# A change to a kernel

A Trainium2 kernel in Tile for eight cores. Each change is traced through the code before it is run; then its result is given, and at the end why.

## The reference

~~~python
import numpy as np
import jax
import jax.numpy as jnp
def _softmax(x, axis=-1):
    return jax.nn.softmax(x, axis=axis)
def _gelu(x):
    return jax.nn.gelu(x, approximate=True)
def _silu(x):
    return jax.nn.silu(x)
def _sigmoid(x):
    return jax.nn.sigmoid(x)
def _layernorm(x, axis=-1, eps=1e-05):
    m = jnp.mean(x, axis=axis, keepdims=True)
    v = jnp.var(x, axis=axis, keepdims=True)
    return (x - m) / jnp.sqrt(v + eps)
def _scatter_add(tgt, idx, src, axis=0):
    return tgt.at[idx].add(src)
def _segment_sum(src, seg, n):
    return jax.ops.segment_sum(src, seg, n)
kernel_name = 'mk_seq_postln_d1_jaxref_r8_12b81b'
def setup_float32(seed: int=0):
    np.random.seed(seed)
    _w = jnp.asarray
    def _L0_attn_setup():
        import jax, jax.numpy as jnp
        import numpy as np
        _J6 = jnp.array([[0, 0, 0, 0, 0, 1], [0, 0, 0, 0, -1, 0], [0, 0, 0, 1, 0, 0], [0, 0, 1, 0, 0, 0], [0, -1, 0, 0, 0, 0], [1, 0, 0, 0, 0, 0]], dtype=jnp.float32)
        _PAIRS = [(0, 1), (0, 2), (0, 3), (1, 2), (1, 3), (2, 3)]
        _H = 16
        _SCALE = 6.0 ** (-0.5)
        def _plucker_lines(p1, p2):
            parts = [p1[..., i] * p2[..., j] - p1[..., j] * p2[..., i] for i, j in _PAIRS]
            lines = jnp.stack(parts, axis=-1)
            n = jnp.linalg.norm(lines, axis=-1, keepdims=True)
            return lines / jnp.maximum(n, 1e-12)
        key = jax.random.key(0)
        ks = jax.random.split(key, 9)
        B, T, D, H = (2, 256, 128, _H)
        std = 0.02
        return {'x': jax.random.normal(ks[0], (B, T, D), jnp.float32), 'W1_q': jax.random.normal(ks[1], (4 * H, 2 * D), jnp.float32) * std, 'W2_q': jax.random.normal(ks[2], (4 * H, 2 * D), jnp.float32) * std, 'W1_k': jax.random.normal(ks[3], (4 * H, D), jnp.float32) * std, 'W2_k': jax.random.normal(ks[4], (4 * H, D), jnp.float32) * std, 'Wv': jax.random.normal(ks[5], (D, D), jnp.float32) * std, 'bv': jnp.zeros((D,), jnp.float32), 'Wo': jax.random.normal(ks[6], (D, D), jnp.float32) * std, 'bo': jnp.zeros((D,), jnp.float32)}
    _L0_attn_in = _L0_attn_setup()
    def _L0_ffn_setup():
        import jax, jax.numpy as jnp
        import numpy as np
        B, S, H, I, E_ROUTED, TOP_K = (8, 256, 128, 256, 8, 2)
        def _expert(x, Wg, Wu, Wd):
            return jax.nn.silu(x @ Wg.T) * (x @ Wu.T) @ Wd.T
        key = jax.random.key(0)
        ks = jax.random.split(key, 9)
        s = 0.02
        return {'x': jax.random.normal(ks[0], (B, S, H), dtype=jnp.float32), 'Wg_s': jax.random.normal(ks[1], (I, H), dtype=jnp.float32) * s, 'Wu_s': jax.random.normal(ks[2], (I, H), dtype=jnp.float32) * s, 'Wd_s': jax.random.normal(ks[3], (H, I), dtype=jnp.float32) * s, 'Wg': jax.random.normal(ks[4], (E_ROUTED, I, H), dtype=jnp.float32) * s, 'Wu': jax.random.normal(ks[5], (E_ROUTED, I, H), dtype=jnp.float32) * s, 'Wd': jax.random.normal(ks[6], (E_ROUTED, H, I), dtype=jnp.float32) * s, 'Wr': jax.random.normal(ks[7], (E_ROUTED, H), dtype=jnp.float32) * s, 'rb': jnp.zeros((E_ROUTED,), dtype=jnp.float32)}
    _L0_ffn_in = _L0_ffn_setup()
    _d = {'L0_attn_x': _L0_attn_in['x'], 'L0_attn_W1_q': _L0_attn_in['W1_q'], 'L0_attn_W2_q': _L0_attn_in['W2_q'], 'L0_attn_W1_k': _L0_attn_in['W1_k'], 'L0_attn_W2_k': _L0_attn_in['W2_k'], 'L0_attn_Wv': _L0_attn_in['Wv'], 'L0_attn_bv': _L0_attn_in['bv'], 'L0_attn_Wo': _L0_attn_in['Wo'], 'L0_attn_bo': _L0_attn_in['bo'], 'L0_ffn_Wg_s': _L0_ffn_in['Wg_s'], 'L0_ffn_Wu_s': _L0_ffn_in['Wu_s'], 'L0_ffn_Wd_s': _L0_ffn_in['Wd_s'], 'L0_ffn_Wg': _L0_ffn_in['Wg'], 'L0_ffn_Wu': _L0_ffn_in['Wu'], 'L0_ffn_Wd': _L0_ffn_in['Wd'], 'L0_ffn_Wr': _L0_ffn_in['Wr'], 'L0_ffn_rb': _L0_ffn_in['rb']}
    _x0 = _d['L0_attn_x']
    _d['L0_attn_x'] = jax.random.normal(jax.random.fold_in(jax.random.key(0), 1), (16, 512, 128), dtype=_x0.dtype)
    del _x0
    return _d
def reference_float32(L0_attn_x, L0_attn_W1_q, L0_attn_W2_q, L0_attn_W1_k, L0_attn_W2_k, L0_attn_Wv, L0_attn_bv, L0_attn_Wo, L0_attn_bo, L0_ffn_Wg_s, L0_ffn_Wu_s, L0_ffn_Wd_s, L0_ffn_Wg, L0_ffn_Wu, L0_ffn_Wd, L0_ffn_Wr, L0_ffn_rb):
    def _L0_attn_ref(x, W1_q, W2_q, W1_k, W2_k, Wv, bv, Wo, bo):
        import jax, jax.numpy as jnp
        import numpy as np
        _J6 = jnp.array([[0, 0, 0, 0, 0, 1], [0, 0, 0, 0, -1, 0], [0, 0, 0, 1, 0, 0], [0, 0, 1, 0, 0, 0], [0, -1, 0, 0, 0, 0], [1, 0, 0, 0, 0, 0]], dtype=jnp.float32)
        _PAIRS = [(0, 1), (0, 2), (0, 3), (1, 2), (1, 3), (2, 3)]
        _H = 16
        _SCALE = 6.0 ** (-0.5)
        def _plucker_lines(p1, p2):
            parts = [p1[..., i] * p2[..., j] - p1[..., j] * p2[..., i] for i, j in _PAIRS]
            lines = jnp.stack(parts, axis=-1)
            n = jnp.linalg.norm(lines, axis=-1, keepdims=True)
            return lines / jnp.maximum(n, 1e-12)
        B, T, D = x.shape
        H = _H
        dh = D // H
        x_prev = jnp.pad(x[:, :-1, :], ((0, 0), (1, 0), (0, 0)))
        bg = jnp.concatenate([x, x_prev], axis=-1)
        q1 = (bg @ W1_q.T).reshape(B, T, H, 4)
        q2 = (bg @ W2_q.T).reshape(B, T, H, 4)
        k1 = (x @ W1_k.T).reshape(B, T, H, 4)
        k2 = (x @ W2_k.T).reshape(B, T, H, 4)
        q = _plucker_lines(q1, q2).transpose(0, 2, 1, 3)
        k = _plucker_lines(k1, k2).transpose(0, 2, 1, 3)
        Jk = k @ _J6.T
        logits = jnp.einsum('bhtc,bhsc->bhts', q, Jk) * _SCALE
        causal = jnp.tril(jnp.ones((T, T), dtype=bool))
        logits = jnp.where(causal[None, None], logits, -jnp.inf)
        attn = jax.nn.softmax(logits, axis=-1)
        v = (x @ Wv.T + bv).reshape(B, T, H, dh).transpose(0, 2, 1, 3)
        o = jnp.einsum('bhts,bhsd->bhtd', attn, v)
        o = o.transpose(0, 2, 1, 3).reshape(B, T, D)
        return o @ Wo.T + bo
    def _L0_ffn_ref(x, Wg_s, Wu_s, Wd_s, Wg, Wu, Wd, Wr, rb):
        import jax, jax.numpy as jnp
        import numpy as np
        B, S, H, I, E_ROUTED, TOP_K = (8, 256, 128, 256, 8, 2)
        def _expert(x, Wg, Wu, Wd):
            return jax.nn.silu(x @ Wg.T) * (x @ Wu.T) @ Wd.T
        shared = _expert(x, Wg_s, Wu_s, Wd_s)
        logits = jnp.einsum('bsh,eh->bse', x, Wr) + rb
        probs = jax.nn.sigmoid(logits)
        scores, idx = jax.lax.top_k(probs, TOP_K)
        cw = (jax.nn.one_hot(idx, E_ROUTED, dtype=x.dtype) * scores[..., None]).sum(-2)
        out = shared
        for e in range(E_ROUTED):
            out = out + cw[..., e:e + 1] * _expert(x, Wg[e], Wu[e], Wd[e])
        return out
    x = L0_attn_x
    x = _layernorm(x + _L0_attn_ref(x, L0_attn_W1_q, L0_attn_W2_q, L0_attn_W1_k, L0_attn_W2_k, L0_attn_Wv, L0_attn_bv, L0_attn_Wo, L0_attn_bo), axis=-1)
    x = _layernorm(x + _L0_ffn_ref(x, L0_ffn_Wg_s, L0_ffn_Wu_s, L0_ffn_Wd_s, L0_ffn_Wg, L0_ffn_Wu, L0_ffn_Wd, L0_ffn_Wr, L0_ffn_rb), axis=-1)
    return x
_drawn_inputs = setup_float32
def setup_float32(seed=0):
    import zlib
    import numpy as np
    out = dict(_drawn_inputs(seed))
    spreads = {'L0_attn_bv': (0.0, 0.352), 'L0_attn_bo': (0.0, 0.1), 'L0_ffn_rb': (0.0, 0.8)}
    factors = {'L0_attn_W1_q': 8.0,
     'L0_attn_W2_q': 8.0,
     'L0_attn_W1_k': 8.0,
     'L0_attn_W2_k': 8.0,
     'L0_attn_Wv': 8.0,
     'L0_ffn_Wg_s': 6.799,
     'L0_ffn_Wu_s': 6.698,
     'L0_ffn_Wd_s': 6.644,
     'L0_ffn_Wg': 8.0,
     'L0_ffn_Wu': 8.0,
     'L0_ffn_Wd': 8.0,
     'L0_ffn_Wr': 8.0}
    for name, (base, spread) in spreads.items():
        noise = np.random.default_rng([zlib.crc32(name.encode()), seed]).standard_normal(out[name].shape)
        drawn = base * np.exp(spread * noise) if base else spread * noise
        out[name] = jnp.asarray(drawn.astype(out[name].dtype))
    for name, factor in factors.items():
        out[name] = (out[name] * factor).astype(out[name].dtype)
    return out
def setup_inputs():
    return {k: jnp.asarray(v).astype(jnp.bfloat16) for k, v in setup_float32(0).items()}
def reference(**inputs):
    out = reference_float32(**{k: v.astype(jnp.float32) for k, v in inputs.items()})
    return jax.tree.map(lambda v: v.astype(jnp.bfloat16), out)
~~~

## The kernel

This version passes the check below.

~~~python
import concourse.bass as bass
import concourse.tile as tile
from concourse import mybir
from concourse.masks import make_identity
BF = mybir.dt.bfloat16
F16 = mybir.dt.float16
F32 = mybir.dt.float32
ALU = mybir.AluOpType
ACT = mybir.ActivationFunctionType
AX = mybir.AxisListType
SCALE = 6.0 ** -0.5
def input_shard_spec():
    return {"L0_attn_x": (("core_a", "core_b", "hbm"), None, None)}
def view(ap, off, dims):
    return bass.AP(ap.tensor, ap.offset + off, [list(ap.ap[0])] + [list(d) for d in dims])
def kernel(tc, ins, outs):
    nc = tc.nc
    out = outs[0]
    x = ins["L0_attn_x"]
    V, S, G, PE = nc.vector, nc.scalar, nc.gpsimd, nc.tensor
    NB, T, D, H, E = 2, 512, 128, 16, 8
    with (
        tc.sbuf_pool(name="const", bufs=1) as cp,
        tc.sbuf_pool(name="work", bufs=2) as wp,
        tc.sbuf_pool(name="work1", bufs=1) as w1,
        tc.sbuf_pool(name="pp", bufs=2) as pp,
        tc.sbuf_pool(name="ffn", bufs=4) as fp,
        tc.psum_pool(name="ps", bufs=5) as ps,
        tc.psum_pool(name="po", bufs=1) as po,
        tc.psum_pool(name="pm", bufs=2) as pm,
    ):
        xT = cp.tile([128, NB, 16 + T], BF, name="xT")
        wq = cp.tile([128, 256], BF, name="wq")
        wk = cp.tile([128, 128], BF, name="wk")
        wvT = cp.tile([128, 128], BF, name="wvT")
        woT = cp.tile([128, 128], BF, name="woT")
        wgT = cp.tile([128, 9, 2, 128], BF, name="wgT")
        wuT = cp.tile([128, 9, 2, 128], BF, name="wuT")
        wdT = cp.tile([128, 2, 9, 128], BF, name="wdT")
        wrb = cp.tile([8, 128], BF, name="wrb")
        rb_b = cp.tile([128, E], BF, name="rb_b")
        bo_r = cp.tile([1, D], BF, name="bo_r")
        one_r = cp.tile([1, 128], BF, name="one_r")
        bv_c = cp.tile([128, 1], BF, name="bv_c")
        def tr(dst, src):
            nc.sync.dma_start_transpose(out=dst, in_=src)
        tr(xT[:, 0, 16:16 + T], x[0])
        S.dma_start(out=wq[0:64], in_=ins["L0_attn_W1_q"][:, :])
        nc.sync.dma_start(out=wk[0:64], in_=ins["L0_attn_W1_k"][:, :])
        S.dma_start(out=wq[64:128], in_=ins["L0_attn_W2_q"][:, :])
        nc.sync.dma_start(out=wk[64:128], in_=ins["L0_attn_W2_k"][:, :])
        tr(wvT[:], ins["L0_attn_Wv"][:, :])
        tr(xT[:, 1, 16:16 + T], x[1])
        tr(woT[:], ins["L0_attn_Wo"][:, :])
        for nm, dst in (("Wu", wuT), ("Wg", wgT)):
            tr(dst[:, 0].rearrange("p a i -> p (a i)"), ins["L0_ffn_%s_s" % nm][:, :])
            tr(dst[:, 1:9].rearrange("p e a i -> p (e a i)"), ins["L0_ffn_" + nm][:].rearrange("e h d -> (e h) d"))
        tr(wdT[:, :, 0], ins["L0_ffn_Wd_s"][:, :])
        tr(wdT[:, :, 1:9].rearrange("p a e i -> p a (e i)"), ins["L0_ffn_Wd"][:].rearrange("e i h -> (e i) h"))
        S.preload_act_table_set("natural_log_exp_and_others")
        idb = cp.tile([128, 128], BF, name="idb")
        idh = cp.tile([128, 128], F16, name="idh")
        make_identity(nc, idb[:])
        make_identity(nc, idh[:])
        idf = cp.tile([128, 128], F32, name="idf")
        ones = cp.tile([128, 1], BF, name="ones")
        G.memset(ones[:], 1.0)
        G.memset(one_r[:], 1.0)
        I32 = mybir.dt.int32
        wrank = cp.tile([128, 4, E], I32, name="wrank")
        for e in range(E):
            G.memset(wrank[:, :, e], E - 1 - e)
        G.memset(xT[:, :, 0:16], 0.0)
        wqm = cp.tile([128, 2, 64], BF, name="wqm")
        wqp = cp.tile([128, 2, 64], BF, name="wqp")
        wkm = cp.tile([128, 2, 64], BF, name="wkm")
        pw = pm.tile([128, 3, 128], BF, name="w_ps", tag="m")
        PE.transpose(pw[:, 0], wq[:, 0:128], idb[:])
        PE.transpose(pw[:, 1], wq[:, 128:256], idb[:])
        PE.transpose(pw[:, 2], wk[:], idb[:])
        for w, dst in ((0, wqm), (1, wqp), (2, wkm)):
            for hf in range(2):
                (S.copy if w == 2 else V.tensor_copy)(
                    dst[:, hf].rearrange("p (k c h) -> p k c h", k=2, c=4),
                    pw[:, w].rearrange("p (k f h c) -> p k f c h", k=2, f=2, c=4)[:, :, hf])
        q_all = cp.tile([128, NB, 2, 4, 2, 128], F16, name="q_all")
        V.memset(q_all[:].bitcast(F32), 0.0)
        for b in range(NB):
            for hf in range(2):
                for w, v in ((0, -1.0), (1, 1.0)):
                    G.memset(q_all[:, b, hf, :, w, 0:64].rearrange("p i (h c) -> p i h c", c=8)[:, :, :, 6], v)
        hmask = cp.tile([128, 8], F32, name="hmask")
        G.memset(hmask[:], 1.0)
        G.affine_select(out=hmask[:], in_=hmask[:], pattern=[[-8, 8]], compare_op=ALU.is_ge, fill=0.0,
                        base=0, channel_multiplier=1)
        G.affine_select(out=hmask[:], in_=hmask[:], pattern=[[8, 8]], compare_op=ALU.is_ge, fill=0.0,
                        base=7, channel_multiplier=-1)
        G.dma_start(out=bv_c[:], in_=ins["L0_attn_bv"][:].rearrange("(p o) -> p o", o=1))
        G.dma_start(out=bo_r[:], in_=ins["L0_attn_bo"][:].rearrange("(o d) -> o d", o=1))
        G.dma_start(out=wrb[:], in_=ins["L0_ffn_Wr"][:, :])
        G.dma_start(out=rb_b[:], in_=ins["L0_ffn_rb"][:].partition_broadcast(128))
        vx = cp.tile([128, NB, H, 4, 9], F16, name="vx")
        G.memset(vx[:, :, :, :, 8], 1.0)
        qT = cp.tile([128, NB, 2, T], F16, name="qT")
        kms = cp.tile([128, 4, 8, T], F16, name="kms")
        for n in (1, 2, 3):
            G.memset(kms[:, n].bitcast(F32), 0.0)
        kM = {}
        n2_all = cp.tile([128, 4, 8, 8], F32, name="n2_all")
        rp_all = cp.tile([128, 4, 8, 8], F32, name="rp_all")
        flag = cp.tile([1, 1], mybir.dt.int32, name="flag")
        cws = cp.tile([128, NB, 4, E], F16, name="cws")
        xes = cp.tile([128, NB, E, T], F16, name="xes")
        o_sb = cp.tile([128, 4, NB, 2, 64], F16, name="o_sb")
        x2T = cp.tile([128, NB, T], F16, name="x2T")
        bv_f = cp.tile([128, 1], F32, name="bv_f")
        wrT = cp.tile([128, E], F32, name="wrT")
        def small_setup():
            V.tensor_copy(idf[:], idb[:])
            V.tensor_copy(bv_f[:], bv_c[:])
            pr = pm.tile([128, 1024], BF, name="m_ps", tag="m")
            PE.transpose(pr[:, 0:8], wrb[:], idb[0:8, 0:8])
            V.tensor_copy(wrT[:], pr[:, 0:8])
        def proj(dst, b, hf):
            for i in range(4):
                xi = xT[:, b, 16 + i * 128:16 + (i + 1) * 128]
                PE.matmul(dst[:, i, 0:64], lhsT=xi, rhs=wqm[:, hf], start=True, stop=False, skip_group_check=True)
                PE.matmul(dst[:, i, 0:64], lhsT=xT[:, b, 15 + i * 128:15 + (i + 1) * 128], rhs=wqp[:, hf],
                          start=False, stop=True, skip_group_check=True)
                PE.matmul(dst[:, i, 64:128], lhsT=xi, rhs=wkm[:, hf], start=True, stop=True, skip_group_check=True)
        def values(b):
            pj = pm.tile([128, 4, 128], F32, name="m_ps", tag="m")
            for i in range(4):
                PE.matmul(pj[:, i], lhsT=xT[:, b, 16 + i * 128:16 + (i + 1) * 128], rhs=wvT[:],
                          start=True, stop=True, skip_group_check=True)
            V.tensor_copy(vx[:, b, :, :, 0:8].rearrange("p h i d -> p i h d"), pj[:].rearrange("p i (h d) -> p i h d", d=8))
        def rsqrt(dst, v, n):
            h = wp.tile([128, n], mybir.dt.int32, name="nr_i%d" % n)
            t = wp.tile([128, n], F32, name="nr_t%d" % n)
            V.tensor_scalar(h[:], v.bitcast(mybir.dt.int32), 1, None, ALU.logical_shift_right)
            V.tensor_scalar(dst.bitcast(mybir.dt.int32), h[:], -1.0, float(0x5F3759DF), ALU.mult, ALU.add)
            for _ in range(2):
                V.tensor_tensor(t[:], dst, dst, ALU.mult)
                V.scalar_tensor_tensor(t[:], t[:], -0.5, v, ALU.mult, ALU.mult)
                V.scalar_tensor_tensor(dst, t[:], 1.5, dst, ALU.add, ALU.mult)
        def lines(b, hf):
            first = b == 0 and hf == 0
            pj = pm.tile([128, 4, 128], F32, name="m_ps", tag="m")[:]
            proj(pj, b, hf)
            t1 = w1.tile([128, 8, 6, 8], F32, name="t1", tag="ev%d" % max(0, 2 * b + hf - 1))
            t2 = wp.tile([128, 8, 6, 8], F32, name="t2")
            pr_sb = wp.tile([128, 4, 128], F32, name="pr_sb")
            (S.copy if b == 0 else V.tensor_copy)(pr_sb[:], pj)
            pr_ = pr_sb[:].rearrange("p i (w k c h) -> p (i w) k c h", w=2, k=2, c=4)
            idx = 0
            for i in range(3):
                n = 3 - i
                pi = pr_[:, :, 0, i:i + 1, :].broadcast_to([128, 8, n, 8])
                ri = pr_[:, :, 1, i:i + 1, :].broadcast_to([128, 8, n, 8])
                V.tensor_tensor(t1[:, :, idx:idx + n], pi, pr_[:, :, 1, i + 1:4, :], ALU.mult)
                V.tensor_tensor(t2[:, :, idx:idx + n], ri, pr_[:, :, 0, i + 1:4, :], ALU.mult)
                idx += n
            L = wp.tile([128, 8, 6, 8], F32, name="L")
            V.tensor_tensor(L[:], t1[:], t2[:], ALU.subtract)
            sq = wp.tile([128, 8, 6, 8], F32, name="sq")
            if first:
                S.square(sq[:], L[:])
            else:
                V.tensor_tensor(sq[:], L[:], L[:], ALU.mult)
            n2, rp = n2_all[:, 2 * b + hf], rp_all[:, 2 * b + hf]
            V.tensor_reduce(n2, sq[:].rearrange("p u c h -> p u h c"), AX.X, ALU.add)
            rm = wp.tile([128, 4, 8], F32, name="rm")
            if first:
                V.tensor_scalar(n2, n2, 1e-24, 65536.0, ALU.max, ALU.mult)
                S.activation(rp, n2, ACT.Ln)
                S.activation(rp, rp, ACT.Exp, scale=-0.5)
                V.tensor_scalar(rp, rp, 256.0, None, ALU.mult)
            else:
                V.tensor_scalar(n2, n2, 1e-24, None, ALU.max)
                rsqrt(rp.rearrange("p u h -> p (u h)"), n2.rearrange("p u h -> p (u h)"), 64)
            V.tensor_scalar(rm[:], rp.rearrange("p (i w) h -> p i w h", w=2)[:, :, 1], -1.0, None, ALU.mult)
            qv = q_all[:, b, hf, :, :, 0:64].rearrange("p i w (h c) -> p i w c h", c=8)
            Lv = L[:].rearrange("p (i w) c h -> p i w c h", w=2)
            rv = rp.rearrange("p (i w) h -> p i w h", w=2)
            V.tensor_tensor(qv[:, :, 0, 0:6], Lv[:, :, 0],
                            rv[:, :, 0].unsqueeze(2).broadcast_to([128, 4, 6, 8]), ALU.mult)
            for c0, st in ((0, 5), (2, 1), (1, 3)):
                rr = rm[:] if c0 == 1 else rv[:, :, 1]
                src = L[:].rearrange("p (i w) c h -> p i w c h", w=2)[:, :, 1, c0 + st::-st]
                V.tensor_tensor(qv[:, :, 1, 5 - c0 - st:6 - c0:st], src[:, :, 0:2],
                                rr.unsqueeze(2).broadcast_to([128, 4, 2, 8]), ALU.mult)
            if first:
                G.tensor_scalar(n2, n2, 1.0 / 65536.0, None, ALU.mult)
            yield
            km = kms[:, 2 * b + hf]
            kM[b, hf] = km
            pk = pm.tile([128, 512], F16, name="k_ps", tag="m")
            pq = pm.tile([128, 4, 128], F16, name="q_ps", tag="m")
            kT = wp.tile([128, 512], F16, name="kT")
            def ktr(i):
                PE.transpose(pk[:, i * 128:(i + 1) * 128], q_all[:, b, hf, i, 1], idh[:])
            ktr(0)
            for i in range(4) if first else ():
                PE.transpose(pq[:, i], q_all[:, b, hf, i, 0], idh[:])
            for i in range(1, 4):
                ktr(i)
            for i in () if first else range(4):
                PE.transpose(pq[:, i], q_all[:, b, hf, i, 0], idh[:])
            if first:
                S.copy(qT[:, b, hf], pq[:].rearrange("p i t -> p (i t)"))
                for c0, c1 in ((0, 128), (128, 512)):
                    V.tensor_copy(kT[:, c0:c1], pk[:, c0:c1])
                    for h in (0, 1):
                        V.tensor_scalar(km[:, h, c0:c1], kT[:, c0:c1], hmask[:, h:h + 1], None, ALU.mult)
                yield
                hs_ = (4, 5, 2, 3, 6, 7)
            else:
                with tc.high_priority(offset=1000):
                    V.tensor_copy(kT[:], pk[:])
                    for h in (4, 5, 2, 3, 6, 7) if b == 0 else (0, 1, 4, 5, 2, 3, 6, 7):
                        nc.sync.dma_start(out=km[8 * h:8 * h + 8, h], in_=kT[8 * h:8 * h + 8])
                    V.tensor_copy(qT[:, b, hf], pq[:].rearrange("p i t -> p (i t)"))
                    for h in (0, 1) if b == 0 else ():
                        V.tensor_scalar(km[:, h], kT[:], hmask[:, h:h + 1], None, ALU.mult)
                hs_ = ()
            for h in hs_:
                V.tensor_scalar(km[:, h], kT[:], hmask[:, h:h + 1], None, ALU.mult)
            yield
        last_exp = {}
        off = {0: 0, 1: 512, 3: 896, 2: 1024}
        units = [(b, gp, pr, k) for b in range(NB) for gp in range(2) for pr in range(2) for k in range(5)]
        banks, pts, oaccs = {}, {}, {}
        def emit_qk(n):
            b, gp, pr, k = units[n]
            def qk(dst, gi, hh, j):
                PE.matmul(dst, lhsT=kM[b, gp][:, gi * 4 + 2 * pr + hh, j * 128:(j + 1) * 128],
                          rhs=qT[:, b, gp, j * 128:T], start=True, stop=True, skip_group_check=True)
            st = [ps.tile([128, 512], F32, name="s_ps", tag="s") for _ in range(2)]
            for hh in range(2):
                if k == 4:
                    for gi in range(2):
                        qk(st[hh][:, 256 * gi:256 * gi + 256], gi, hh, 2)
                elif k % 2 == 0:
                    qk(st[hh][:], k // 2, hh, 0)
                else:
                    qk(st[hh][:, 0:384], k // 2, hh, 1)
                    qk(st[hh][:, 384:512], k // 2, hh, 3)
            banks[n] = st
        def emit_exp(n):
            b, gp, pr, k = units[n]
            if k == 0:
                pts[n // 5] = pp.tile([128, 2, 2, 1280], F16, name="p_t", tag="p%d" % pr)
            pt = pts[n // 5]
            st = banks.pop(n)
            for hh in range(2):
                if k == 4:
                    last_exp[b] = S.activation(pt[:, :, hh, 1024:1280], st[hh][:].rearrange("p (g c) -> p g c", g=2),
                                               ACT.Exp, scale=SCALE)
                else:
                    c = 512 * (k % 2)
                    S.activation(pt[:, k // 2, hh, c:c + 512], st[hh][:], ACT.Exp, scale=SCALE)
            if k == 4:
                blk, pat = pt[:, :, :, 1024:1152], [[0, 2], [0, 2], [1, 128]]
            elif k % 2 == 0:
                blk, pat = pt[:, k // 2, :, 0:128], [[0, 2], [1, 128]]
            else:
                blk = pt[:, k // 2, :, 512:1280].rearrange("p h (u c) -> p h u c", c=384)[:, :, :, 0:128]
                pat = [[0, 2], [0, 2], [1, 128]]
            G.affine_select(out=blk, in_=blk, pattern=pat, compare_op=ALU.is_ge,
                            fill=0.0, base=0, channel_multiplier=-1)
        def emit_av(grp, hd):
            b, gp, pr, _ = units[5 * grp]
            gi, hh = divmod(hd, 2)
            if pr == 0 and hd == 0:
                oaccs[b, gp] = po.tile([128, 4, 8 * 9], F32, name="o_acc", tag="o")
            oacc, pt = oaccs[b, gp], pts[grp]
            h8 = gi * 4 + 2 * pr + hh
            h = gp * 8 + h8
            for i in range(4):
                for j in range(i + 1):
                    o0 = off[j] + 128 * (i - j)
                    PE.matmul(oacc[:, i, h8 * 9:h8 * 9 + 9], lhsT=pt[:, gi, hh, o0:o0 + 128],
                              rhs=vx[:, b, h, j], start=(j == 0), stop=(j == i), skip_group_check=True)
            if pr == 1 and hd == 3:
                ov = oacc[:].rearrange("p i (h d) -> p i h d", d=9)
                rs = wp.tile([128, 4, 8], F32, name="rs")
                with tc.high_priority(offset=1000):
                    V.reciprocal(rs[:], ov[:, :, :, 8])
                    V.tensor_tensor(o_sb[:, :, b, gp].rearrange("p i (h d) -> p i h d", d=8),
                                    ov[:, :, :, 0:8], rs[:].unsqueeze(3).broadcast_to([128, 4, 8, 8]), ALU.mult)
        eps = cp.tile([128, 1], F32, name="eps")
        G.memset(eps[:], 1e-5)
        def layernorm(src, dst, n, act=False):
            st = wp.tile([128, n, 6], F32, name="st%d" % n)
            mv = wp.tile([128, n, 2], F32, name="mv%d" % n)
            for i in range(n):
                V.bn_stats(st[:, i], src[:, i])
            for i in range(n):
                V.bn_aggr(mv[:, i], st[:, i])
            rstd = wp.tile([128, n], F32, name="rstd%d" % n)
            if act:
                for _ in range(act):
                    yield
                S.activation(rstd[:], mv[:, :, 1], ACT.Ln, bias=eps[:, 0:1])
                S.activation(rstd[:], rstd[:], ACT.Exp, scale=-0.5)
            else:
                v = wp.tile([128, n], F32, name="var%d" % n)
                V.tensor_scalar(v[:], mv[:, :, 1], 1e-5, None, ALU.add)
                rsqrt(rstd[:], v[:], n)
            for i in range(n):
                V.tensor_scalar(dst[:, i], src[:, i], mv[:, i, 0:1], rstd[:, i:i + 1], ALU.subtract, ALU.mult)
        def post_attn(b, W):
            late = b == 1
            pt = pm.tile([128, 1024], F16, name="m_ps", tag="m")
            for i in range(4):
                PE.transpose(pt[:, i * 128:(i + 1) * 128], o_sb[:, i, b].rearrange("p f d -> p (f d)"), idh[:])
            oT = wp.tile([128, T], F16, name="oT")
            V.tensor_scalar(oT[:], pt[:, 0:T], bv_f[:, 0:1], None, ALU.add)
            for _ in range(W[0]):
                yield
            pa = pm.tile([128, 4, 128], F32, name="m_ps", tag="m")
            for i in range(4):
                PE.matmul(pa[:, i], lhsT=xT[:, b, 16 + i * 128:16 + (i + 1) * 128], rhs=idb[:], start=True, stop=False,
                          skip_group_check=True)
                PE.matmul(pa[:, i], lhsT=one_r[:], rhs=bo_r[:], start=False, stop=False, skip_group_check=True)
                PE.matmul(pa[:, i], lhsT=oT[:, i * 128:(i + 1) * 128], rhs=woT[:], start=False, stop=True,
                          skip_group_check=True)
            x2 = w1.tile([128, 4, D], F32, name="x2")
            yield from layernorm(pa, x2, 4, W[1])
            for _ in range(W[2]):
                yield
            pt = pm.tile([128, 512], F32, name="m_ps", tag="m")
            for i in range(4):
                PE.transpose(pt[:, i * 128:(i + 1) * 128], x2[:, i], idf[:])
            x2Tf = w1.tile([128, T], F32, name="x2Tf")
            V.tensor_copy(x2Tf[:], pt[:])
            x2Tb = x2T[:, b]
            (S.copy if late else V.tensor_copy)(x2Tb.rearrange("p (i t) -> p t i", i=4),
                                                  pt[:].rearrange("p (t i) -> p t i", i=4))
            for _ in range(W[3]):
                yield
            pl = pm.tile([128, 4, E], F32, name="m_ps", tag="m")
            for i in range(4):
                PE.matmul(pl[:, i], lhsT=x2Tf[:, i * 128:(i + 1) * 128], rhs=wrT[:], start=True, stop=True,
                          skip_group_check=True)
            p = wp.tile([128, 4, E], F32, name="p")
            V.tensor_tensor(p[:], pl[:], rb_b[:].unsqueeze(1).broadcast_to([128, 4, E]), ALU.add)
            if not late:
                for _ in range(W[4]):
                    yield
                S.activation(p[:], p[:], ACT.Exp, scale=-1.0)
                V.tensor_scalar(p[:], p[:], 1.0, None, ALU.add)
                V.reciprocal(p[:], p[:])
            else:
                for _ in range(W[4]):
                    yield
                S.activation(p[:], p[:], ACT.Tanh, scale=0.5)
                V.tensor_scalar(p[:], p[:], 0.5, 0.5, ALU.mult, ALU.add)
            key = wp.tile([128, 4, E], F32, name="key")
            V.scalar_tensor_tensor(key[:].bitcast(I32), p[:].bitcast(I32), -8, wrank[:], ALU.bitwise_and, ALU.bitwise_or)
            top = wp.tile([128, 4, 8], F32, name="top")
            for i in range(4):
                V.max(top[:, i], key[:, i])
            sel = wp.tile([128, 4, E], F32, name="sel")
            V.tensor_tensor(sel[:], key[:], top[:, :, 1:2].broadcast_to([128, 4, E]), ALU.is_ge)
            cw = cws[:, b]
            V.tensor_tensor(cw, sel[:], p[:], ALU.mult)
            for _ in range(W[5]):
                yield
            for e in range(E):
                gate(b, e, late)
                if b == 0 or e % 2:
                    yield
        def gate(b, e, late=False):
            cw, xe, x2Tb = cws[:, b], xes[:, b], x2T[:, b]
            if isinstance(e, int):
                ce, xo = cw[:, :, e:e + 1], xe[:, e]
            else:
                ce, xo = cw[:, :, bass.ds(e, 1)], pick(xe, e)
            pb = pm.tile([128, 512], F32, name="m_ps", tag="m")
            for i in range(4):
                PE.matmul(pb[:, i * 128:(i + 1) * 128], lhsT=ce[:, i].to_broadcast([128, 128]),
                          rhs=idh[:], start=True, stop=True, skip_group_check=True)
            src = pb[:].rearrange("p (t i) -> p i t", i=4)
            xo = xo.rearrange("p (i t) -> p i t", i=4)
            xi = x2Tb.rearrange("p (i t) -> p i t", i=4)
            if late and e in (3, 5, 7):
                cb = fp.tile([128, 4, 128], F16, name="cb")
                S.copy(cb[:], src)
                G.tensor_tensor(xo, cb[:], xi, ALU.mult)
            else:
                V.tensor_tensor(xo, src, xi, ALU.mult)
        def gated(b, e):
            return x2T[:, b] if e == 0 else xes[:, b, e - 1]
        def part(b, half=None):
            subs = range(4) if half is None else range(2 * half, 2 * half + 2)
            pool, tag = (pm, "m") if half == 0 else (po, "o")
            pieces = [(e, (a,)) for e in range(9) for a in range(2)] if half is None else [(e, (0, 1)) for e in range(9)]
            pt = dict(b=b, subs=subs, last=b == 1 and half == 1, pool=pool, tag=tag, hs={})
            return [(pt, n, e, aa) for n, (e, aa) in enumerate(pieces)]
        def up(pt, n, e, aa):
            b, subs = pt["b"], pt["subs"]
            c0, c1 = 128 * subs[0], 128 * (subs[-1] + 1)
            xe = gated(b, e)
            g_ = ps.tile([128, len(aa), c1 - c0], F32, name="s_ps", tag="s")
            u_ = ps.tile([128, len(aa), c1 - c0], F32, name="s_ps", tag="s")
            for k, a in enumerate(aa):
                PE.matmul(g_[:, k], lhsT=wgT[:, e, a], rhs=x2T[:, b, c0:c1], start=True, stop=True, skip_group_check=True)
            for k, a in enumerate(aa):
                PE.matmul(u_[:, k], lhsT=wuT[:, e, a], rhs=xe[:, c0:c1], start=True, stop=True, skip_group_check=True)
            sg = fp.tile([128, len(aa), c1 - c0], BF, name="sg")
            S.activation(sg[:], g_[:], ACT.Silu)
            h = fp.tile([128, len(aa), c1 - c0], BF, name="h")
            if n % 3 == 2 and not (pt["last"] and n > 6):
                us = fp.tile([128, len(aa), c1 - c0], BF, name="us")
                S.copy(us[:], u_[:])
                G.tensor_tensor(h[:], sg[:], us[:], ALU.mult)
            else:
                V.tensor_tensor(h[:], sg[:], u_[:], ALU.mult)
            pt["hs"][n] = h
        def down(pt, n, e, aa):
            b, subs = pt["b"], pt["subs"]
            if n == 0:
                pt["acc"] = pt["pool"].tile([128, len(subs), 128], F32, name="f_acc", tag=pt["tag"])
                for k, i in enumerate(subs):
                    PE.matmul(pt["acc"][:, k], lhsT=x2T[:, b, 128 * i:128 * i + 128], rhs=idh[:],
                              start=(k == 0), stop=False, skip_group_check=True)
            h = pt["hs"].pop(n)
            for ka, a in enumerate(aa):
                for k, i in enumerate(subs):
                    PE.matmul(pt["acc"][:, k], lhsT=h[:, ka, 128 * k:128 * k + 128], rhs=wdT[:, a, e],
                              start=False, stop=(e == 8 and a == 1), skip_group_check=True)
            if e == 8 and aa[-1] == 1:
                mine = cp.tile([128, len(subs), D], BF, name="mine%d_%d" % (b, subs[0]))
                if pt["last"]:
                    S.preload_act_table_set("natural_log_exp_and_others")
                for _ in layernorm(pt["acc"], mine, len(subs), int(pt["last"])):
                    pass
                gather((b, subs, mine))
        def gather(done):
            b, subs, mine = done
            n = len(subs) * D
            every = w1.tile([128, 8, n], BF, name="every%d_%d" % (b, subs[0]), tag="ev%d" % (b * (1 + subs[0] // 2)))
            with tc.collective(replica_groups=[list(range(8))], shared_outs=[every[:]], sems=1) as cc:
                (recv,) = cc.sems
                inc = cc.remote_dma_broadcast_einops(every[:], mine[:].rearrange("p i d -> p (i d)"),
                                                     remote_sem=recv, repeat="R p f -> S p R f")
                cc.wait_inc(recv, inc, acquire=[every[:]])
            ov = out[:].rearrange("(r b) (p i) d -> b p r i d", b=2, p=128)[b]
            for r0 in range(0, 8, 4):
                nc.sync.dma_start(out=ov[:, r0:r0 + 4, subs[0]:subs[-1] + 1].rearrange("p r i d -> p r (i d)"),
                                  in_=every[:, r0:r0 + 4])
        def check():
            c2 = w1.tile([128, 4, 64], F32, name="c2")
            n2v, rpv = [t[:].rearrange("p r u h -> p r (u h)") for t in (n2_all, rp_all)]
            G.tensor_tensor(c2[:], rpv, rpv, ALU.mult)
            G.tensor_tensor(c2[:], c2[:], n2v, ALU.mult)
            for _ in range(3):
                yield
            chk = wp.tile([128, 4], F32, name="chk")
            V.tensor_reduce(chk[:], c2[:], AX.X, ALU.max)
            ok = wp.tile([128, 4], BF, name="ok")
            V.tensor_scalar(ok[:], chk[:], 2.0, None, ALU.is_le)
            for _ in range(2):
                yield
            pc = pm.tile([1, 4], F32, name="c_ps", tag="m")
            PE.matmul(pc[:], lhsT=ones[:], rhs=ok[:], start=True, stop=True)
            mn = wp.tile([1, 1], F32, name="mn")
            V.tensor_reduce(mn[:], pc[:], AX.X, ALU.min)
            V.tensor_scalar(flag[:], mn[:], 127.5, None, ALU.is_lt)
        def pick(ap, n):
            d = ["d%d" % k for k in range(len(ap.shape) - 2)]
            return ap[:, bass.ds(n, 1)].rearrange("p o %s -> p (o %s) %s" % (" ".join(d), d[0], " ".join(d[1:])))
        def true_max():
            neg = w1.tile([128, 128], F16, name="neg")
            G.memset(neg[:], 0.0)
            G.affine_select(out=neg[:], in_=neg[:], pattern=[[-1, 128]], compare_op=ALU.is_ge, fill=-60000.0,
                            base=0, channel_multiplier=1)
            km_, q_ = kms[:].rearrange("p r h t -> p (r h) t"), qT[:].rearrange("p b f t -> p (b f) t")
            v_ = vx[:].rearrange("p b h i d -> p (b h) i d")
            o_ = o_sb[:].rearrange("p i b f (h d) -> p i (b f h) d", d=8)
            with tc.For_i(0, 4, 1) as r, tc.For_i(0, 8, 1) as h:
                km, q, v = pick(km_, r * 8 + h), pick(q_, r), pick(v_, r * 8 + h)
                mx = wp.tile([128, 4], F32, name="mx")
                for i in range(4):
                    n = 128 * (i + 1)
                    pl = ps.tile([128, 512], F32, name="s_ps", tag="s")
                    PE.matmul(pl[:, 0:n], lhsT=q[:, n - 128:n], rhs=km[:, 0:n], start=True, stop=False,
                              skip_group_check=True)
                    PE.matmul(pl[:, n - 128:n], lhsT=idh[:], rhs=neg[:], start=False, stop=True, skip_group_check=True)
                    V.tensor_reduce(mx[:, i:i + 1], pl[:, 0:n], AX.X, ALU.max)
                fix = w1.tile([128, 4, 16, 8], F16, name="fix")
                V.memset(fix[:], 0.0)
                V.tensor_scalar(fix[:, :, bass.ds(h, 1), 6], mx[:].unsqueeze(2), -1.0, None, ALU.mult)
                pf = pm.tile([128, 512], F16, name="f_ps", tag="m")
                for i in range(4):
                    PE.transpose(pf[:, i * 128:(i + 1) * 128], fix[:, i].rearrange("p h c -> p (h c)"), idh[:])
                V.tensor_tensor(q, q, pf[:], ALU.add)
                st = [ps.tile([128, 512], F32, name="s_ps", tag="s") for _ in range(3)]
                p = w1.tile([128, 1280], F16, name="p1")
                for j, dst in ((0, st[0][:]), (1, st[1][:, 0:384]), (3, st[1][:, 384:512]), (2, st[2][:, 0:256])):
                    PE.matmul(dst, lhsT=km[:, j * 128:(j + 1) * 128], rhs=q[:, j * 128:T], start=True, stop=True,
                              skip_group_check=True)
                for k, n in ((0, 512), (1, 512), (2, 256)):
                    S.activation(p[:, 512 * k:512 * k + n], st[k][:, 0:n], ACT.Exp, scale=SCALE)
                for j in range(4):
                    G.affine_select(out=p[:, off[j]:off[j] + 128], in_=p[:, off[j]:off[j] + 128], pattern=[[1, 128]],
                                    compare_op=ALU.is_ge, fill=0.0, base=0, channel_multiplier=-1)
                oa = pm.tile([128, 4, 9], F32, name="oa_ps", tag="m")
                for i in range(4):
                    for j in range(i + 1):
                        o0 = off[j] + 128 * (i - j)
                        PE.matmul(oa[:, i], lhsT=p[:, o0:o0 + 128], rhs=v[:, j], start=(j == 0), stop=(j == i),
                                  skip_group_check=True)
                rs = wp.tile([128, 4], F32, name="rs1")
                V.reciprocal(rs[:], oa[:, :, 8])
                V.tensor_tensor(o_[:, :, bass.ds(r * 8 + h, 1)], oa[:, :, 0:8].unsqueeze(2),
                                rs[:].unsqueeze(2).unsqueeze(3).broadcast_to([128, 4, 1, 8]), ALU.mult)
            g = post_attn(0, (0, 0, 0, 0, 0, 1))
            next(g)
            with tc.For_i(0, E, 1) as e:
                gate(0, e)
        def run(*gens):
            for g in gens:
                for _ in g:
                    pass
        def seq(*items):
            for it in items:
                if it is None:
                    yield
                elif not hasattr(it, "send"):
                    it()
                    yield
                else:
                    yield from it
        ET = mybir.EngineType
        with tc.manual_schedule(engines={ET.PE, ET.Activation}):
            l00, l01 = lines(0, 0), lines(0, 1)
            next(l00)
            next(l01)
            with tc.high_priority(offset=3000):
                next(l00)
            emit_qk(0)
            with tc.high_priority(offset=2000):
                run(l00)
            emit_qk(1)
            fills = {0: [seq(lambda: values(0))], 1: [seq(small_setup)], 6: [lines(1, 0)], 7: [l01], 14: [lines(1, 1)],
                     16: [seq(lambda: values(1))], 26: [seq(check())],
                     23: [post_attn(0, (1, 2, 2, 2, 1, 2))]}
            defer = {6: 15, 14: 23}
            active = []
            for n in range(40):
                emit_exp(n)
                if n // 5 == 4:
                    for hd in {1: (0, 1), 2: (2, 3)}.get(n % 5, ()):
                        emit_av(3, hd)
                elif n >= 5 and n % 5:
                    emit_av(n // 5 - 1, n % 5 - 1)
                for g in fills.get(n, []):
                    if n in defer:
                        next(g)
                        fills.setdefault(defer[n], []).append(g)
                    else:
                        active.append(g)
                active = [g for g in active if next(g, 0) is None]
                if n + 2 < 40:
                    emit_qk(n + 2)
            for hd in range(4):
                active = [g for g in active if next(g, 0) is None]
                emit_av(7, hd)
            run(*active)
            pieces = part(0) + part(1, 0) + part(1, 1)
        bad = nc.values_load(flag[0:1, 0:1], min_val=0, max_val=1)
        with tc.If(bad):
            true_max()
        with tc.manual_schedule(engines={ET.PE, ET.Activation}):
            active = [post_attn(1, (1, 0, 9, 2, 1, 3))]
            for n in range(3):
                if n:
                    with tc.high_priority(offset=1000):
                        next(active[0])
                up(*pieces[n])
            for n in range(len(pieces)):
                with tc.high_priority(offset=1000):
                    active = [g for g in active if next(g, 0) is None]
                if n + 3 < len(pieces):
                    up(*pieces[n + 3])
                down(*pieces[n])
~~~

## The check

Each version is built for the chip and then run in the instruction-level simulator with its race detector on. The run must end, and the outputs must be finite and agree with the reference within bounds. A version can fail by a data race, a semaphore race, a deadlock, NaN or inf, wrong values, a read of memory that it has not written, or a refusal by the build. The simulator fills memory that was never written with NaN and refuses most reads of bytes that still belong to an earlier tile. Tile gives a tile its slot at its first write; tiles of one tag take their slots in the order in which the code first writes them, while other ready work may be reordered; a deadlock over slots is found when the kernel is built.

## Change 1, to the kernel above

~~~diff
--- before.py
+++ after.py
@@ -316,13 +316,14 @@
                 PE.transpose(pt[:, i * 128:(i + 1) * 128], o_sb[:, i, b].rearrange("p f d -> p (f d)"), idh[:])
             oT = wp.tile([128, T], F16, name="oT")
             V.tensor_scalar(oT[:], pt[:, 0:T], bv_f[:, 0:1], None, ALU.add)
-            for _ in range(W[0]):
-                yield
             pa = pm.tile([128, 4, 128], F32, name="m_ps", tag="m")
             for i in range(4):
-                PE.matmul(pa[:, i], lhsT=xT[:, b, 16 + i * 128:16 + (i + 1) * 128], rhs=idb[:], start=True, stop=False,
+                PE.matmul(pa[:, i], lhsT=xT[:, b, 16 + i * 128:16 + (i + 1) * 128], rhs=idb[:], start=(i == 0), stop=False,
                           skip_group_check=True)
                 PE.matmul(pa[:, i], lhsT=one_r[:], rhs=bo_r[:], start=False, stop=False, skip_group_check=True)
+            for _ in range(W[0]):
+                yield
+            for i in range(4):
                 PE.matmul(pa[:, i], lhsT=oT[:, i * 128:(i + 1) * 128], rhs=woT[:], start=False, stop=True,
                           skip_group_check=True)
             x2 = w1.tile([128, 4, D], F32, name="x2")
@@ -398,7 +399,7 @@
             pieces = [(e, (a,)) for e in range(9) for a in range(2)] if half is None else [(e, (0, 1)) for e in range(9)]
             pt = dict(b=b, subs=subs, last=b == 1 and half == 1, pool=pool, tag=tag, hs={})
             return [(pt, n, e, aa) for n, (e, aa) in enumerate(pieces)]
-        def up(pt, n, e, aa):
+        def up(pt, n, e, aa, h=None):
             b, subs = pt["b"], pt["subs"]
             c0, c1 = 128 * subs[0], 128 * (subs[-1] + 1)
             xe = gated(b, e)
@@ -410,7 +411,8 @@
                 PE.matmul(u_[:, k], lhsT=wuT[:, e, a], rhs=xe[:, c0:c1], start=True, stop=True, skip_group_check=True)
             sg = fp.tile([128, len(aa), c1 - c0], BF, name="sg")
             S.activation(sg[:], g_[:], ACT.Silu)
-            h = fp.tile([128, len(aa), c1 - c0], BF, name="h")
+            if h is None:
+                h = fp.tile([128, len(aa), c1 - c0], BF, name="h")
             if n % 3 == 2 and not (pt["last"] and n > 6):
                 us = fp.tile([128, len(aa), c1 - c0], BF, name="us")
                 S.copy(us[:], u_[:])
@@ -520,6 +522,8 @@
             next(g)
             with tc.For_i(0, E, 1) as e:
                 gate(0, e)
+            for n in range(2):
+                up(*pieces[n], h=pieces[n][0]["hs"][n])
         def run(*gens):
             for g in gens:
                 for _ in g:
@@ -545,9 +549,9 @@
                 run(l00)
             emit_qk(1)
             fills = {0: [seq(lambda: values(0))], 1: [seq(small_setup)], 6: [lines(1, 0)], 7: [l01], 14: [lines(1, 1)],
-                     16: [seq(lambda: values(1))], 26: [seq(check())],
-                     23: [post_attn(0, (1, 2, 2, 2, 1, 2))]}
-            defer = {6: 15, 14: 23}
+                     16: [seq(lambda: values(1))], 24: [seq(check())],
+                     26: [post_attn(0, (1, 2, 1, 2, 1, 3))]}
+            defer = {6: 15, 14: 25}
             active = []
             for n in range(40):
                 emit_exp(n)
@@ -566,20 +570,22 @@
                 if n + 2 < 40:
                     emit_qk(n + 2)
             for hd in range(4):
-                active = [g for g in active if next(g, 0) is None]
+                if hd == 0:
+                    active = [g for g in active if next(g, 0) is None]
                 emit_av(7, hd)
-            run(*active)
             pieces = part(0) + part(1, 0) + part(1, 1)
+            up(*pieces[0])
+            up(*pieces[1])
         bad = nc.values_load(flag[0:1, 0:1], min_val=0, max_val=1)
         with tc.If(bad):
             true_max()
         with tc.manual_schedule(engines={ET.PE, ET.Activation}):
-            active = [post_attn(1, (1, 0, 9, 2, 1, 3))]
-            for n in range(3):
-                if n:
-                    with tc.high_priority(offset=1000):
-                        next(active[0])
-                up(*pieces[n])
+            active = [post_attn(1, (1, 0, 9, 2, 1, 3))] + active
+            with tc.high_priority(offset=1000):
+                next(active[0])
+            up(*pieces[2])
+            with tc.high_priority(offset=1000):
+                next(active[0])
             for n in range(len(pieces)):
                 with tc.high_priority(offset=1000):
                     active = [g for g in active if next(g, 0) is None]
~~~

### Trace

1. The hunks, in order.
- `post_attn`: the W[0] yield moves behind the x and bias matmuls. `start` becomes `(i == 0)`, and the oT matmuls get their own loop. This touches `pa` (pool `pm`, tag "m", one bank).
- `up`: takes an optional tile `h`; otherwise it allocates from `fp` as before.
- `true_max`: ends with `up` of pieces 0 and 1 into the existing h tiles.
- `fills`/`defer`: check goes 26→24, `post_attn(0)` 23→26 with new counts, and the second half of `lines(1, 1)` 23→25.
- End of the first block: only one advance over the hd loop, no `run(*active)`, then `up` of pieces 0 and 1 before the If.
- Second block: `post_attn(1)` plus the leftover generator, and `up(*pieces[2])` between two advances.

2. Do the accumulations in `pa` survive the interleaving? `pa` is [128,4,128] F32, which is 2048 bytes: one whole bank. For i=0, `start=True` clears the bank's written-bits and overwrites columns 0–127; the `one_r` matmul adds there. For i=1, `start=False` meets clear bits in columns 128–255 and overwrites; its bias matmul adds. i=3 does the same in 384–511. The Trainium skill's PSUM page allows this idiom: the start flag only on the bank's first matmul, with later groups in disjoint columns. In the second loop all four ranges have their bits set, so `lhsT=oT[...]` adds. Had every i kept `start=True`, i=3 would have cleared 0–2 and the oT product would have replaced x + bo; `start=(i == 0)` is what prevents that. PE runs matmuls in program order, so the start goes first.

3. Can another matmul hit that bank while `pa` is open? Two `pm`, one `po` and five `ps` tiles take eight separate banks. `pa` owns its slot until the layernorm reads finish, so only its own matmuls reach the bank.

4. Generator trips for `post_attn(0, (1, 2, 1, 2, 1, 3))`, appended and advanced at n=26.
- n=26: pt, oT, pa opened. n=27: oT matmuls, bn_stats, and the first of two act yields; n=28 the second.
- n=29: rstd, x2, W[2] yield. n=30: transposes, x2Tf, x2T; yields at 30 and 31.
- n=32: `pl`, p, yield. n=33: Exp, key, cw; yields at 33, 34, 35.
- n=36 to 39: gates 0 to 3. At hd=0: gate 4.

The generator is then suspended with gates 5 to 7 left.

5. Is o_sb for b=0 complete at n=26? `emit_av(3, hd)` runs at n=21 (hd 0, 1) and n=22 (hd 2, 3), and hd=3 writes o_sb[:, :, 0, 1]. The gp=0 part came earlier. Yes.

6. Do the "m" slots cycle without a deadlock? At n=25 `lines(1, 1)` takes pk and pq; both are freed by V copies to kT and qT that wait for no later PE work. At n=26 pt takes one and pa the other. pt is freed by the oT tensor_scalar. Check advances as follows: c2 at 24, yields at 24, 25, 26; chk and ok at 27, yields at 27 and 28; `pc` at 29. pc takes the slot pt left. pa was completed at 27 and is freed by the x2 scaling emitted at 29. The transpose tile at 30 needs pc's or pa's slot, and both releases depend only on work already emitted. Between the opening of pa and its oT matmuls no other "m" tile is written, so no cycle forms.

7. Is `kM[1, 1]` present before its use? The first half of `lines(1, 1)` still runs at n=14, writing q_all, n2_all and rp_all. The second half is placed in fills[25], sets `kM[b, hf]` and writes kms and qT. The first unit with b=1, gp=1 is 30, emitted by `emit_qk(n + 2)` at n=28. Three trips remain, and Tile orders the DMAs before the matmuls.

8. Does check at n=24 read finished data? Entries 0 to 3 of n2_all and rp_all were written by first halves, the last at n=14; the G rescale of entry 0 is also earlier. `flag` is written at n=29, so the value is produced before `nc.values_load`. That check does not hang over into the dropped `run(*active)`.

9. What does the new early `up` read? Pieces 0 and 1 are (e=0, a=0) and (e=0, a=1), and `gated(0, 0)` is x2T[:, 0], written at n=30. wgT and wuT are loaded at the start. g_ and u_ for both come to four "s" tiles out of five, after all exp tiles are consumed. The two h tiles go into pt["hs"] under 0 and 1.

10. Is the branch consistent? `true_max` is called after `pieces` is bound, so the closure finds the name, and `pieces[n][0]["hs"][n]` exists because nothing has popped it. Inside, `next(g)` with (0,0,0,0,0,1) runs to the W[5] yield, hence rewrites x2T and cws; then all eight gates; then `up` rewrites both h tiles from the new x2T. Without that last loop h would be stale on this path. `h[:]` is BF in SBUF, written by V since n%3 is 0 or 1. sg is a fresh `fp` tile released inside. The h tiles stay owned until `down` 0 and 1, so their slots cannot be handed on.

11. Gates 5 to 7 after the If: in the second block `active` is [post_attn(1), post_attn(0)]. The two explicit advances use `active[0]`, which is `post_attn(1)`. In the loop, n=0, 1, 2 emit gates 5, 6, 7; at n=3 the generator ends and is dropped. First reader of xes[:, 0, 5] is e=6, piece 12, emitted as `up(*pieces[n + 3])` at n=9. If the branch ran, these gates recompute the same values from the updated cws. At n=0 `up(pieces[3])` has e=1 and reads xes[:, 0, 0], written at n=36 of the first block.

12. Second block slots. `post_attn(1)` takes pt and pa; the second advance closes pa and emits its layernorm, with W[1]=0 choosing the V path. Gate 5's pb then takes pt's slot, gate 6 another free one. For `fp`, h holds 0, 1, 2, then 3 before `down(0)`: four live out of bufs=4, and piece 4 follows the first pop. The `po` slot of oaccs[1, 1] is freed by the V division emitted in `emit_av(7, 3)`, before `f_acc` is first written.

13. Activation tables: Silu now precedes the If, and Exp plus Silu occur inside. The ScalarE page says that the compiler puts a load before every activation needing one, and the branch ends on Silu as the fall-through does. How the builder tracks that over a branch is not printed.

14. Forecast: no fault found. The riskiest new access is the delayed oT accumulation into an open `pa`, closed by `start=(i == 0)` with all four column ranges in one bank. Next comes the h tile held over the If, closed by the refill in `true_max`. What remains open is builder behaviour around tiles living across the If. The version is expected to pass.

Verdict before the run: it passes the check (chance of passing: 88 in 100).

### Result

The version passed the check.

## Why change 1 passed

A near version gave wrong values:

~~~text
AssertionError: relative error 1.218291e+00 > 2e-2
assert 1.2182912494748674 < 0.02
~~~

From that version to this one:

~~~diff
--- before.py
+++ after.py
@@ -319,5 +319,5 @@
             pa = pm.tile([128, 4, 128], F32, name="m_ps", tag="m")
             for i in range(4):
-                PE.matmul(pa[:, i], lhsT=xT[:, b, 16 + i * 128:16 + (i + 1) * 128], rhs=idb[:], start=True, stop=False,
+                PE.matmul(pa[:, i], lhsT=xT[:, b, 16 + i * 128:16 + (i + 1) * 128], rhs=idb[:], start=(i == 0), stop=False,
                           skip_group_check=True)
                 PE.matmul(pa[:, i], lhsT=one_r[:], rhs=bo_r[:], start=False, stop=False, skip_group_check=True)
@@ -400,5 +400,5 @@
             pt = dict(b=b, subs=subs, last=b == 1 and half == 1, pool=pool, tag=tag, hs={})
             return [(pt, n, e, aa) for n, (e, aa) in enumerate(pieces)]
-        def up(pt, n, e, aa):
+        def up(pt, n, e, aa, h=None):
             b, subs = pt["b"], pt["subs"]
             c0, c1 = 128 * subs[0], 128 * (subs[-1] + 1)
@@ -412,5 +412,6 @@
             sg = fp.tile([128, len(aa), c1 - c0], BF, name="sg")
             S.activation(sg[:], g_[:], ACT.Silu)
-            h = fp.tile([128, len(aa), c1 - c0], BF, name="h")
+            if h is None:
+                h = fp.tile([128, len(aa), c1 - c0], BF, name="h")
             if n % 3 == 2 and not (pt["last"] and n > 6):
                 us = fp.tile([128, len(aa), c1 - c0], BF, name="us")
@@ -522,4 +523,6 @@
             with tc.For_i(0, E, 1) as e:
                 gate(0, e)
+            for n in range(2):
+                up(*pieces[n], h=pieces[n][0]["hs"][n])
         def run(*gens):
             for g in gens:
@@ -568,7 +571,10 @@
                     emit_qk(n + 2)
             for hd in range(4):
-                active = [g for g in active if next(g, 0) is None]
+                if hd == 0:
+                    active = [g for g in active if next(g, 0) is None]
                 emit_av(7, hd)
             pieces = part(0) + part(1, 0) + part(1, 1)
+            up(*pieces[0])
+            up(*pieces[1])
         bad = nc.values_load(flag[0:1, 0:1], min_val=0, max_val=1)
         with tc.If(bad):
@@ -576,9 +582,9 @@
         with tc.manual_schedule(engines={ET.PE, ET.Activation}):
             active = [post_attn(1, (1, 0, 9, 2, 1, 3))] + active
-            for n in range(3):
-                if n:
-                    with tc.high_priority(offset=1000):
-                        next(active[0])
-                up(*pieces[n])
+            with tc.high_priority(offset=1000):
+                next(active[0])
+            up(*pieces[2])
+            with tc.high_priority(offset=1000):
+                next(active[0])
             for n in range(len(pieces)):
                 with tc.high_priority(offset=1000):
~~~

The riskiest spot is the `pa` bank in `post_attn`. `pa` is [128, 4, 128] F32, 2048 bytes, one whole bank, and the change holds four accumulations open in it: x and bo for all i, then, after the W[0] yield, `oT` for all i. The rule comes from the PSUM page: a matmul with the start flag clears the written-bits of its whole bank in the quadrants it writes, not only of its columns. With `start=(i == 0)` the one clear comes first; i = 1, 2, 3 find clear bits in their own columns and overwrite, and every later matmul adds.

The near version's removed line shows what this prevents: `start=True` for every i, already split from the `oT` matmuls. There the starts for i = 1, 2, 3 clear the earlier groups' bits. The last, at i = 3, leaves columns 0–383 clear, so `oT` overwrites x + bo for i = 0, 1, 2 and adds only for i = 3. Three quarters of the tokens lose the residual, finite and with no error raised, which fits `relative error 1.218291e+00 > 2e-2`.

The kernel before the change also had `start=True` for every i, but finished all three matmuls of one i before the next start. The other differing lines move the first `up` calls and gates 5 to 7, and add the refill of `h` in `true_max`; none of them touches `pa`.

On a chip. No chip run of this version is shown, and a pass in the simulator leaves that open.

The trace in hindsight. Step 2 decided it: it named the bank-wide clear and foretold the near version's loss of x + bo. Its counts hold on recount: gates 5 to 7 left after hd = 0, `pc` at n=29, `emit_qk(30)` at n=28, four `h` tiles live before `down` of piece 0. The result settles that the build accepts tiles held over `tc.If`, the doubt in step 14. Step 13 rested on unprinted builder behaviour. Whether the `true_max` arm ran is not shown, so step 10's refill of `h` there stands on the code alone.

To carry over. When a change splits an accumulation so that several column groups of one PSUM bank are open at once, check that only the first matmul issued into that bank and quadrants carries the start flag, and that the groups use disjoint columns.
